# A change to a kernel

A Trainium2 kernel in raw Bass. Each change is traced through the code before it is run; then its result is given, and at the end why.

## The inputs

The reference program's inputs, by name, type and shape:

~~~text
x: float32 [32, 128, 1024]
ctx_4096: float32 [32, 128, 1024]
L0_xattn_Wq: float32 [64, 128]
L0_xattn_bq: float32 [64]
L0_xattn_Wk: float32 [64, 128]
L0_xattn_bk: float32 [64]
L0_xattn_Wv: float32 [128, 128]
L0_xattn_bv: float32 [128]
L0_ffn_weight: float32 [1024, 1024]
L0_ffn_bias: float32 [1024]
L0_ffn_gate_w: float32 [8, 1024]
L0_ffn_in_channel_scale: float32 [8, 1024]
L0_ffn_out_channel_scale: float32 [8, 1024]
L1_xattn_Wq: float32 [1024, 1024]
L1_xattn_bq: float32 [1024]
L1_xattn_Wk: float32 [1024, 1024]
L1_xattn_bk: float32 [1024]
L1_ffn_A: float32 [8, 16, 1024]
L1_ffn_B: float32 [8, 1024, 16]
L1_ffn_Wr: float32 [8, 1024]
L1_ffn_br: float32 [8]
~~~

## The kernel

This version passes the check below. Parts that the changes do not touch are left out, as marked.

~~~python
from contextlib import ExitStack
import concourse.bass as bass
from concourse import mybir
F32 = mybir.dt.float32
F32R = mybir.dt.float32r
ALU = mybir.AluOpType
ACT = mybir.ActivationFunctionType
AX_X = mybir.AxisListType.X
P = 128
HALF = 512
EPS = 1e-5
class Steps:
    def __init__(self, sem, per):
        self.sem, self.per = sem, per
    def begin(self, b):
        self.base, self.n = b * self.per, 0
    def chain(self, engine, instruction):
        self.n += 1
        instruction.then_inc(self.sem, 1)
        engine.wait_ge(self.sem, self.base + self.n)
    def end(self):
        assert self.n == self.per, (self.n, self.per)
def build(nc, x, ctx_, wq0, bq0, wk0, bk0, wv0, bv0, w_ffn, b_ffn, gate, ics, ocs,
          wq1, bq1, wk1, bk1, a1, b1, wr1, br1, out):
    NB, S, D = x.shape
    DQK = wq0.shape[0]
    E = gate.shape[0]
    R = a1.shape[1]
    HR = E * R
    T = D // P
    SCALE1 = float(D) ** -0.5
    LORA = 2.0 * E
    TS = T // 2
    assert S == P and HR == P and 2 * DQK == P and D == 2 * HALF
    top = ExitStack()
    with top:
        def sb(name, shape, dt=F32, stack=top):
            return stack.enter_context(nc.sbuf_tensor(name, shape, dt))
        def sem(name, stack=top):
            return stack.enter_context(nc.semaphore(name))
        ident = sb("ident", [P, P])
        ones = sb("ones", [P, T])
        minus_half = sb("minus_half", [P, 1])
        wqkT = sb("wqkT", [P, P])
        wvT = sb("wvT", [P, P])
        bqk_col = sb("bqk_col", [P, 1])
        bv_col = sb("bv_col", [P, 1])
        signT = sb("signT", [P, T, D], F32R)
        gateT = sb("gateT", [P, T, 32])
        fold = sb("fold", [P, E])
        ics3 = sb("ics3", [96, D], F32R)
        ocs3 = sb("ocs3", [96, D], F32R)
        bias_rows = sb("bias_rows", [P, D])
        with ExitStack() as before:
            wf_first = sb("wf_first", [P, TS, D], F32, before)
            wf_last = sb("wf_last", [P, T - TS, D], F32, before)
        m_hi = sb("m_hi", [P, T, D], F32R)
# ... lines 58 to 63 left out
        SLOTS = 8
        m_ring = sb("m_ring", [P, SLOTS, HALF], F32R)
        m_low = nc.dram_tensor("m_low", [2 * T, P, HALF], F32, kind="Internal").ap()
        key_bias = sb("key_bias", [P, T])
        query_bias = sb("query_bias", [P, D])
        bqbk = sb("bqbk", [P, 1])
        lowT = sb("lowT", [P, T, HR + E])
        bT_hi = sb("bT_hi", [P, D], F32R)
        bT_lo = sb("bT_lo", [P, D], F32R)
        br_rows = sb("br_rows", [P, E])
        with ExitStack() as tmp:
# ... lines 75 to 88 left out
            def of_tile(ft, of_split, of_whole):
                return of_split[:, ft, :, :] if ft < TS else of_whole[:, ft - TS, :, :]
# ... lines 91 to 98 left out
            bank = [tmp.enter_context(nc.psum_tensor(f"setup{i}", [P, HALF], F32)) for i in range(8)]
# ... lines 100 to 123 left out
            def low_stage(ft, cols):
                return m_lo_last[:, ft, cols] if ft < TS else m_hi[:, ft - TS, cols]
# ... lines 126 to 132 left out
            with nc.Block() as block:
                @block.sync
                def _(sp):
# ... lines 136 to 144 left out
                    for n, (kind, i) in enumerate(groups):
                        if kind == "m":
                            ft, h = f_order[i // 2], i % 2
                            sp.wait_ge(copied, sum(g[0] != "sign" for g in groups[:n + 1]))
                            sp.dma_start(m_low[h * T + ft],
                                         low_stage(ft, slice(h * HALF, (h + 1) * HALF)).bitcast(F32)).then_inc(m_stored[ft], 16)
                    for ft in range(T):
                        sp.wait_ge(m_stored[ft], 2 * 16)
                @block.gpsimd
                def _(pool):
                    nc.gpsimd.memset(ident[:, :], 0.0).then_inc(ident_made, 1)
                    pool.wait_ge(ident_made, 1)
                    nc.gpsimd.affine_select(out=ident[:, :], in_=ident[:, :], compare_op=ALU.not_equal, fill=1.0,
                                            base=0, pattern=[[-1, P]], channel_multiplier=1).then_inc(ident_made, 1)
                    nc.gpsimd.memset(ones[:, :], 1.0).then_inc(ones_made, 1)
                    nc.gpsimd.memset(minus_half[:, :], -0.5)
                    nc.gpsimd.memset(gateT[:, :, :], 0.0).then_inc(fold_made, 1)
# ... lines 162 to 167 left out
                def _(act):
                    act.dma_start(a_nat[:, :, :].rearrange("p t d -> p (t d)"),
                                  a1.rearrange("h r d -> (h r) d")).then_inc(low_in, 16)
                    for h in range(E):
                        act.dma_start(b_nat[:, :, h * R:(h + 1) * R],
                                      b1[h].rearrange("(t p) r -> p t r", p=P)).then_inc(low_in, 16)
                    act.dma_start(bq1_col[:, :], bq1.rearrange("(t p) -> p t", p=P), allow_slow_non_contiguous=True).then_inc(bias_in, 16)
                    act.dma_start(bk1_col[:, :], bk1.rearrange("(t p) -> p t", p=P), allow_slow_non_contiguous=True).then_inc(bias_in, 16)
                    n_small = 0
                    for dst, src in (
# ... lines 178 to 203 left out
                def _(dve):
                    def split_keys(n):
                        nat, lo = of_tile(f_order[n], wk_nat_split, wk_nat_whole), of_tile(f_order[n], wk_lo_split, wk_lo_whole)
                        dve.wait_ge(wk_in[n], 16)
                        nc.vector.tensor_copy(wk_hi[n % 2][:, :, :], nat).then_inc(wk_hi_made, 1)
                        dve.wait_ge(wk_hi_made, n + 1)
                        nc.vector.tensor_tensor(lo, nat, wk_hi[n % 2][:, :, :].bitcast(F32), ALU.subtract).then_inc(wk_lo_made, 1)
# ... lines 211 to 218 left out
                    for n, (kind, i) in enumerate(groups):
                        if kind == "sign":
                            continue
                        if (kind, i) == ("m", 0):
                            dve.wait_ge(bias_in, 2 * 16)
                            dve.wait_ge(zeroed, 4)
                            for parts, first, full in ((bq_parts, bq_first, bq1_col), (bk_parts, bk_first, bk1_col)):
                                nc.vector.tensor_copy(parts[:, :, 0], full[:, :]).then_inc(bias_split, 1)
                                nc.vector.tensor_copy(first[:, :, 0], full[:, :]).then_inc(bias_split, 1)
                            dve.wait_ge(bias_split, 4)
                            for parts, full in ((bq_parts, bq1_col), (bk_parts, bk1_col)):
# ... lines 230 to 280 left out
                def _(pe):
                    mm = nc.tensor.matmul
                    pe.wait_ge(ident_made, 2)
                    for n, (kind, i) in enumerate(groups):
                        if n >= 8:
                            by_act = groups[n - 8][0] == "sign"
                            pe.wait_ge(signed if by_act else copied,
                                       sum((g[0] == "sign") == by_act for g in groups[:n - 7]))
                        s = bank[n % 8]
# ... lines 290 to 337 left out
                        elif kind == "bq_rows":
                            lo = of_tile(f_order[i], wk_lo_split, wk_lo_whole)
                            pe.wait_ge(bias_split, 6)
                            for t in range(T):
                                mm(s[0:2, 0:P], bq_parts[:, t, :], wk_hi[i % 2][:, t, :], start=t == 0, stop=False)
                                last = mm(s[0:2, 0:P], bq_first[:, t, :], lo[:, t, :], start=False, stop=t == T - 1)
                        else:
                            pe.wait_ge(copied, sum(g[0] != "sign" for g in groups[:n - i]))
                            last = mm(s[:, :], ones[0:2, 0:1].to_broadcast([2, P]), bq_rows[:, i * HALF:(i + 1) * HALF],
                                      start=True, stop=True)
                        last.then_inc(filled, 1)
        with ExitStack() as shared_memory:
# ... lines 350 to 359 left out
        cT_hi = sb("cT_hi", [P, T, P], F32R)
        cT_lo = sb("cT_lo", [P, T, P], F32R)
        neg_max = sb("neg_max", [P, T])
        prob = [sb(f"prob{i}", [P, D]) for i in range(2)]
        p_hi = [sb(f"p_hi{i}", [P, D], F32R) for i in range(2)]
        p_lo = [sb(f"p_lo{i}", [P, D], F32R) for i in range(2)]
        p_sum = sb("p_sum", [P, D])
        x1 = sb("x1", [P, D])
        kw = x1
        kwT = sb("kwT", [P, T, P])
        den_inv = sb("den_inv", [P, T])
        den_rows = prob[0]
        unread = prob[1]
        res = sb("res", [P, D])
        xnT = sb("xnT", [P, T, P])
        oscale = sb("oscale", [P, D])
        c_val = sb("c_val", [P, D])
        stat = [sb(f"stat{i}", [P, 12]) for i in range(4)]
        mean_var = [sb(f"mean_var{i}", [P, 2]) for i in range(4)]
        neg_mean = [sb(f"neg_mean{i}", [P, 1]) for i in range(4)]
        var_eps = [sb(f"var_eps{i}", [P, 1]) for i in range(4)]
        rstd = [sb(f"rstd{i}", [P, 1]) for i in range(4)]
        shift = [sb(f"shift{i}", [P, 1]) for i in range(4)]
        logit = sb("logit", [P, E])
        r_max = [sb(f"r_max{i}", [P, 1]) for i in range(3)]
        r_bias = sb("r_bias", [P, 1])
        r_exp = [sb(f"r_exp{i}", [P, E]) for i in range(2)]
        r_sum = [sb(f"r_sum{i}", [P, 1]) for i in range(3)]
        r_inv = [sb(f"r_inv{i}", [P, 1]) for i in range(3)]
        route = sb("route", [P, E])
        route3 = sb("route3", [P, 96], F32R)
        route3T = sb("route3T", [96, P], F32R)
        key_sum = sb("key_sum", [P, 1])
        key_col = sb("key_col", [P, 1])
        xn_1 = xn_3 = p_sum
        xn_2 = oscale
        result = oscale
        attn = sb("attn", [P, P])
        gate_parts = attn
        attnT = sb("attnT", [P, P])
        low = sb("low", [P, HR])
        lowT_hi = sb("lowT_hi", [P, P], F32R)
        lowT_lo = sb("lowT_lo", [P, P], F32R)
        def psum(name, shape):
            return top.enter_context(nc.psum_tensor(name, shape, F32))
        scores = [psum(f"scores{i}", [P, D]) for i in range(2)]
        acc = psum("acc", [P, D])
        shared = [psum(f"shared{i}", [P, HALF]) for i in range(2)]
        const_made = sem("const_made")
        c_loaded = sem("c_loaded")
        xn_loaded = sem("xn_loaded")
        x1_loaded = sem("x1_loaded")
        val_loaded = sem("val_loaded")
        stored = sem("stored")
        var_ready = [sem(f"var_ready{i}") for i in range(4)]
        shift_ready = [sem(f"shift_ready{i}") for i in range(4)]
        normed = [sem(f"normed{i}") for i in range(4)]
        cT_done = sem("cT_done")
        qk_done = sem("qk_done")
        doubled = sem("doubled")
        v_done = sem("v_done")
        maxscores_done = sem("maxscores_done")
        kw_unit_done = sem("kw_unit_done")
        m_loaded = [sem(f"m_loaded{i}") for i in range(SLOTS)]
        max_turned = sem("max_turned")
        scores_done = sem("scores_done")
        pv_done = sem("pv_done")
        den_done = sem("den_done")
        den_turned = sem("den_turned")
        kwT_done = sem("kwT_done")
        xnT_done = [None] + [sem(f"xnT_done{i}") for i in (1, 2, 3)]
        gate_done = sem("gate_done")
        gate_parts_ready = sem("gate_parts_ready")
        route_done = sem("route_done")
        routeT_done = sem("routeT_done")
        iscale_done = sem("iscale_done")
        oscale_done = sem("oscale_done")
        ffn_done = sem("ffn_done")
        sc1_done = sem("sc1_done")
        attnT_done = sem("attnT_done")
        att_done = sem("att_done")
        low_done = sem("low_done")
        lowT_done = sem("lowT_done")
        out_done = sem("out_done")
# ... lines 444 to 456 left out
        p_lo_ready = sem("p_lo_ready")
        p_summed = sem("p_summed")
        den_inv_ready = sem("den_inv_ready")
        den_rows_ready = sem("den_rows_ready")
        x1_ready = sem("x1_ready")
        kwT_ready = sem("kwT_ready")
        key_col_ready = sem("key_col_ready")
        xnT_a_ready = [None] + [sem(f"xnT_a_ready{i}") for i in (1, 2, 3)]
# ... lines 465 to 478 left out
        x3_ready = sem("x3_ready")
# ... lines 480 to 491 left out
        KW_UNITS = (4, 5, 7, 8, 11, 12, 13, 14, 16)
        def half(h):
            return slice(h * HALF, (h + 1) * HALF)
        def tile4(buf, h):
            return buf[:, 4 * h:4 * h + 4, :].rearrange("p t c -> p (t c)")
        def nth(per, b, n):
            if isinstance(b, int):
                return max(0, per * min(b, NB - 1) + n)
            return b * per + n
        def iterations(engine, body):
            for k in range(3):
                body(k, True, k >= 1, k >= 2)
            with engine.Fori(3, NB) as k:
                body(k, True, True, True)
            body(NB, False, True, True)
            body(NB + 1, False, False, True)
        with nc.Block() as block:
            @block.sync
            def _(sp):
                def low_unit(u):
                    sp.dma_start(m_ring[:, u % SLOTS, :].bitcast(F32), m_low[u]).then_inc(m_loaded[u % SLOTS], 16)
                def body(k, prepare, attend, chain):
                    b, a, c = k, k - 1, k - 2
                    if chain:
# ... lines 516 to 550 left out
            def _(pool):
                def norm_scale(i, b):
                    pool.wait_ge(var_ready[i], nth(1, b, 1))
                    pool.wait_ge(normed[i], nth(2, b - 1, 2) if i == 3 else nth(1, b - 1, 1))
                    pool_norm[i].begin(b)
                    pool_norm[i].chain(pool, nc.gpsimd.tensor_tensor(rstd[i][:, :], var_eps[i][:, :], minus_half[:, :], ALU.pow))
                    nc.gpsimd.tensor_tensor(shift[i][:, :], neg_mean[i][:, :], rstd[i][:, :], ALU.mult).then_inc(shift_ready[i], 1)
                    pool_norm[i].end()
                def body(k, prepare, attend, chain):
                    b, a, c = k, k - 1, k - 2
                    if chain:
# ... lines 562 to 574 left out
            def _(act):
                def normalize(i, b, to, src):
                    act.wait_ge(shift_ready[i], nth(1, b, 1))
                    nc.scalar.activation(to[:, :], src[:, :], ACT.Identity, bias=shift[i][:, :],
                                         scale=rstd[i][:, :]).then_inc(normed[i], 1)
                def normalize_half(i, b, h, to, src):
                    act.wait_ge(shift_ready[i], nth(1, b, 1))
                    nc.scalar.activation(to[:, half(h)], src[:, half(h)], ACT.Identity, bias=shift[i][:, :],
                                         scale=rstd[i][:, :]).then_inc(normed[i], 1)
                def evict_den(a, h):
                    act.wait_ge(den_turned, nth(2, a, h + 1))
                    act.wait_ge(x1_ready, nth(2, a - 1, 2))
                    nc.scalar.activation(den_rows[:, half(h)], scores[1][:, half(h)], ACT.Identity).then_inc(den_rows_ready, 1)
                def transposed_half(i, c):
                    act.wait_ge(xnT_done[i], nth(2, c, 1))
                    nc.scalar.activation(tile4(xnT, 0), shared[0][:, :], ACT.Identity).then_inc(xnT_a_ready[i], 1)
                def body(k, prepare, attend, chain):
                    b, a, c = k, k - 1, k - 2
                    if chain:
# ... lines 594 to 597 left out
                        act.wait_ge(xnT_done[1], nth(2, c, 2))
                        nc.scalar.activation(tile4(xnT, 1), shared[1][:, :], ACT.Identity).then_inc(xnT_b_ready[1], 1)
                    if chain:
                        act.wait_ge(gate_done, nth(1, c, 1))
# ... lines 602 to 612 left out
                    if chain:
                        for h in range(2):
                            act.wait_ge(y_ready, nth(2, c, h + 1))
                            act.wait_ge(ffn_done, nth(2, c - 1, 2))
                            nc.scalar.activation(tile4(y_hi, h), tile4(xnT, h), ACT.Identity).then_inc(y_hi_ready, 1)
                    if chain:
                        for h in range(2):
                            act.wait_ge(oscale_done, nth(2, c, h + 1))
                            act.wait_ge(stored, nth(16, c - 1, 16))
                            nc.scalar.activation(oscale[:, half(h)], shared[h][:, :], ACT.Identity).then_inc(oscale_ready, 1)
                    if attend:
                        act.wait_ge(kw_unit_done, nth(16, a, 16))
                        nc.scalar.activation(kw[:, half(1)], acc[:, half(1)], ACT.Identity).then_inc(kw_ready, 1)
                    for s in range(T):
                        if chain and s == 1:
                            act.wait_ge(key_col_ready, nth(1, c, 1))
                        if attend:
                            act.wait_ge(scores_done, nth(8, a, s + 1))
                            act.wait_ge(p_lo_ready, nth(8, a, s - 1))
                            act.wait_ge(p_summed, nth(7, a, (-1, 0, 1)[s] if s < 3 else s - 2))
                            nc.scalar.activation(prob[s % 2][:, :], scores[s % 2][:, :], ACT.Exp).then_inc(exp_ready, 1)
                        if chain and s == 4:
                            act.wait_ge(y_lo_ready, nth(2, c, 2))
                            transposed_half(2, c)
                        if attend:
                            act.wait_ge(exp_ready, nth(8, a, s + 1))
                            act.wait_ge(pv_done, nth(8, a, s - 1))
                            nc.scalar.activation(p_hi[s % 2][:, :], prob[s % 2][:, :], ACT.Identity).then_inc(p_hi_ready, 1)
                        if chain and s == 3:
                            act.wait_ge(x2_ready, nth(2, c, 2))
                            normalize(2, c, xn_2, res)
                        if chain and s == 6:
                            act_chain.begin(c)
                            act.wait_ge(s_max_ready, nth(1, c, 1))
                            act_chain.chain(act, nc.scalar.activation(r_bias[:, :], r_max[1][:, :], ACT.Identity, scale=SCALE1))
                            act_chain.end()
                            act.wait_ge(attnT_done, nth(1, c - 1, 1))
                            nc.scalar.activation(attn[:, :], shared[0][:, 0:P], ACT.Exp, bias=r_bias[:, :], scale=SCALE1,
                                                 accum_out=r_sum[1][:, :]).then_inc(attn_ready, 1)
                        if prepare and s == 6:
                            normalize(0, b, xn, xn)
                        if chain and s == 6:
                            act.wait_ge(attnT_done, nth(1, c, 1))
                            act.wait_ge(att_done, nth(2, c - 1, 2))
                            nc.scalar.activation(attnT[:, :], shared[1][:, 0:P], ACT.Identity).then_inc(attnT_ready, 1)
                    if prepare:
                        for h in range(2):
                            act.wait_ge(qk_done, nth(2, b, h + 1))
                            nc.scalar.activation(q_hl[0:DQK, half(h)], scores[0][0:DQK, half(h)], ACT.Identity,
                                                 bias=bqk_col[0:DQK, :]).then_inc(q_hi_ready, 1)
                            nc.scalar.activation(k_hh[DQK:P, half(h)], scores[0][DQK:P, half(h)], ACT.Identity,
                                                 bias=bqk_col[DQK:P, :]).then_inc(k_hi_ready, 1)
                    if prepare:
                        act.wait_ge(cT_done, nth(2, b, 1))
                        act.wait_ge(kw_unit_done, nth(16, b - 1, 16))
# ... lines 668 to 680 left out
                    if prepare:
                        act.wait_ge(v_done, nth(2, b, 1))
                        act.wait_ge(pv_done, nth(8, b - 1, 8))
                        nc.scalar.activation(tile4(v_hi, 0), scores[1][:, half(0)], ACT.Identity).then_inc(v_hi_ready, 1)
                        act.wait_ge(v_done, nth(2, b, 2))
                        nc.scalar.activation(tile4(v_hi, 1), scores[1][:, half(1)], ACT.Identity).then_inc(v_hi_ready, 1)
                    if chain:
                        act.wait_ge(l_max_ready, nth(1, c, 1))
# ... lines 689 to 695 left out
            def _(dve):
# ... lines 697 to 702 left out
                def statistics_first(i, b, src):
                    dve.wait_ge(shift_ready[i], nth(1, b - 1, 1))
                    nc.vector.bn_stats(stat[i][:, 0:6], src[:, half(0)])
                def statistics_rest(steps, i, src):
                    steps.chain(dve, nc.vector.bn_stats(stat[i][:, 6:12], src[:, half(1)]))
                    nc.vector.memset(var_eps[i][:, :], EPS)
                    steps.chain(dve, nc.vector.bn_aggr(mean_var[i][:, :], stat[i][:, :]))
                    nc.vector.tensor_scalar(neg_mean[i][:, :], mean_var[i][:, 0:1], -1.0, None, ALU.mult)
                    nc.vector.tensor_tensor(var_eps[i][:, :], mean_var[i][:, 1:2], var_eps[i][:, :], ALU.add).then_inc(var_ready[i], 1)
                def statistics(steps, i, b, src):
                    statistics_first(i, b, src)
                    statistics_rest(steps, i, src)
                def row_maximum(a, t):
                    dve.wait_ge(maxscores_done, nth(8, a, t + 1))
                    dve.wait_ge(max_turned, nth(1, a - 1, 1))
                    nc.vector.tensor_reduce(neg_max[:, t:t + 1], scores[t % 2][:, :], AX_X, ALU.max,
                                            negate=True).then_inc(row_max, 1)
                def transposed_half(i, c):
                    dve.wait_ge(xnT_done[i], nth(2, c, 2))
                    nc.vector.tensor_copy(tile4(xnT, 1), shared[1][:, :]).then_inc(xnT_b_ready[i], 1)
                def key_remainder(b, h):
                    dve.wait_ge(k_hi_ready, nth(2, b, h + 1))
                    nc.vector.scalar_tensor_tensor(k_l1[DQK:P, half(h)], scores[0][DQK:P, half(h)], bqk_col[DQK:P, :],
                                                   k_hh[DQK:P, half(h)].bitcast(F32), ALU.add,
                                                   ALU.subtract).then_inc(k_ready, 1)
                def x1_half(a, h):
                    dve.wait_ge(den_rows_ready, nth(2, a, h + 1))
                    dve_attend.chain(dve, nc.vector.tensor_tensor(den_rows[:, half(h)], acc[:, half(h)], den_rows[:, half(h)], ALU.mult))
                    nc.vector.scalar_tensor_tensor(x1[:, half(h)], den_rows[:, half(h)], bv_col[:, :], x1[:, half(h)],
                                                   ALU.add, ALU.add).then_inc(x1_ready, 1)
                def y_remainder(c, h):
                    dve.wait_ge(y_hi_ready, nth(2, c, h + 1))
                    dve.wait_ge(ffn_done, nth(2, c - 1, 2))
                    nc.vector.tensor_tensor(tile4(y_lo, h), tile4(xnT, h), tile4(y_hi, h).bitcast(F32),
                                            ALU.subtract).then_inc(y_lo_ready, 1)
                def keys_turned(a, h):
                    dve.wait_ge(sc1_done, nth(1, a - 1, 1))
                    dve.wait_ge(kwT_done, nth(2, a, 2 - h))
                    nc.vector.tensor_tensor(kwT[:, 4 * h:4 * h + 4, :], shared[h][:, :].rearrange("p (t c) -> p t c", t=4),
                                            key_bias[:, 4 * h:4 * h + 4].unsqueeze(2).to_broadcast([P, 4, P]),
                                            ALU.add).then_inc(kwT_ready, 1)
                def half_of_x2(c, h):
                    dve.wait_ge(ffn_done, nth(2, c, h + 1))
                    dve.wait_ge(oscale_ready, nth(2, c, h + 1))
                    dve_chain.chain(dve, nc.vector.tensor_tensor(oscale[:, half(h)], shared[h][:, :], oscale[:, half(h)], ALU.mult))
                    nc.vector.tensor_tensor(res[:, half(h)], res[:, half(h)], oscale[:, half(h)], ALU.add).then_inc(x2_ready, 1)
                def body(k, prepare, attend, chain):
# ... lines 750 to 758 left out
                    if chain:
                        dve.wait_ge(route_done, nth(1, c, 1))
                        nc.vector.tensor_reduce(r_max[0][:, :], shared[0][:, P:P + E], AX_X, ALU.max,
                                                negate=True).then_inc(r_max_ready, 1)
                    if attend:
                        row_maximum(a, 3)
# ... lines 765 to 776 left out
                    if chain:
                        for h in range(2):
                            dve.wait_ge(iscale_done, nth(2, c, h + 1))
                            nc.vector.tensor_tensor(tile4(xnT, h), tile4(xnT, h), shared[h][:, :], ALU.mult).then_inc(y_ready, 1)
                    if attend:
                        row_maximum(a, 6)
# ... lines 783 to 788 left out
                    if attend:
                        dve.wait_ge(max_turned, nth(1, a, 1))
                        for h in range(2):
                            nc.vector.tensor_tensor(
                                q_m[0:T, half(h)].rearrange("r (t j) -> r t j", t=4),
                                scores[0][0:T, 0:P].unsqueeze(1).to_broadcast([T, 4, P]),
                                ident[0:T, 4 * h:4 * h + 4].unsqueeze(2).to_broadcast([T, 4, P]),
                                ALU.mult).then_inc(max_ready, 1)
                    if chain:
                        dve.wait_ge(val_loaded, nth(16, c, 16))
                        dve.wait_ge(sc1_done, nth(1, c - 1, 1))
                        dve_chain.chain(dve, nc.vector.tensor_tensor_reduce(
                            out=unread[:, :], in0=c_val[:, :], in1=query_bias[:, :], scale=1.0, scalar=0.0,
                            op0=ALU.mult, op1=ALU.add, accum_out=key_sum[:, :]))
                        nc.vector.tensor_tensor(key_col[:, :], key_sum[:, :], bqbk[:, :], ALU.add).then_inc(key_col_ready, 1)
                        dve.wait_ge(biased, nth(1, c, 1))
                    for s in range(T):
                        if attend:
                            dve.wait_ge(p_hi_ready, nth(8, a, s + 1))
                            dve.wait_ge(pv_done, nth(8, a, s - 1))
                            nc.vector.tensor_tensor(p_lo[s % 2][:, :], prob[s % 2][:, :], p_hi[s % 2][:, :].bitcast(F32),
                                                    ALU.subtract).then_inc(p_lo_ready, 1)
                            if s == 1:
                                dve.wait_ge(xnT_done[1], nth(2, c, 2))
                                dve.wait_ge(den_done, nth(1, a - 1, 1))
                                nc.vector.tensor_tensor(p_sum[:, :], prob[0][:, :], prob[1][:, :], ALU.add).then_inc(p_summed, 1)
                            if s >= 2:
                                dve.wait_ge(p_summed, nth(7, a, s - 1))
                                nc.vector.tensor_tensor(p_sum[:, :], p_sum[:, :], prob[s % 2][:, :], ALU.add).then_inc(p_summed, 1)
                        if chain and s == 0:
                            half_of_x2(c, 0)
                        if chain and s == 1:
                            half_of_x2(c, 1)
                            dve.wait_ge(x2_ready, nth(2, c, 2))
                            statistics(dve_chain, 2, c, res)
                        if chain and s == 3:
                            transposed_half(2, c)
                        if prepare and s == 3:
                            dve.wait_ge(xn_loaded, nth(16, b, 16))
                            dve_prepare.begin(b)
                            statistics(dve_prepare, 0, b, xn)
                            dve_prepare.end()
                        if chain and s == 4:
                            dve.wait_ge(sc1_done, nth(1, c, 1))
                            nc.vector.tensor_reduce(r_max[1][:, :], shared[0][:, 0:P], AX_X, ALU.max,
                                                    negate=True).then_inc(s_max_ready, 1)
                        if attend and s in (4, 6):
                            keys_turned(a, (6 - s) // 2)
                        if chain and s == 6:
                            dve.wait_ge(attn_ready, nth(1, c, 1))
                            dve_chain.chain(dve, nc.vector.reciprocal(r_inv[1][:, :], r_sum[1][:, :]))
                    if chain:
                        for h in (1, 0):
                            dve.wait_ge(att_done, nth(2, c, 2 - h))
                            nc.vector.scalar_tensor_tensor(res[:, half(h)], shared[h][:, :], r_inv[1][:, :], res[:, half(h)],
                                                           ALU.mult, ALU.add).then_inc(x3_ready, 1)
                    if chain:
                        dve.wait_ge(x3_ready, nth(2, c, 2))
                        statistics(dve_chain, 3, c, res)
                    if attend:
                        dve.wait_ge(den_done, nth(1, a, 1))
                        dve.wait_ge(den_turned, nth(2, a - 1, 2))
                        nc.vector.reciprocal(den_inv[:, :], scores[1][:, 0:T * T].rearrange("p (t e) -> p t e", t=T)[:, :, 0]
                                             ).then_inc(den_inv_ready, 1)
                    if prepare:
                        for h in range(2):
                            dve.wait_ge(q_hi_ready, nth(2, b, h + 1))
                            nc.vector.scalar_tensor_tensor(q_hl[DQK:P, half(h)], scores[0][0:DQK, half(h)], bqk_col[0:DQK, :],
                                                           q_hl[0:DQK, half(h)].bitcast(F32), ALU.add,
                                                           ALU.subtract).then_inc(q_ready, 1)
                        for h in range(2):
                            dve.wait_ge(cT_hi_ready, nth(2, b, h + 1))
                            nc.vector.tensor_tensor(tile4(cT_lo, h), shared[h][:, :], tile4(cT_hi, h).bitcast(F32),
                                                    ALU.subtract).then_inc(cT_lo_ready, 1)
                    if attend:
                        dve.wait_ge(pv_done, nth(8, a, 8))
                        dve.wait_ge(x1_loaded, nth(16, a, 16))
                        x1_half(a, 0)
                    if chain:
                        transposed_half(3, c)
                    if attend:
                        x1_half(a, 1)
                    if attend:
                        dve.wait_ge(x1_ready, nth(2, a, 2))
                        statistics_first(1, a, x1)
                    if chain:
                        dve.wait_ge(low_done, nth(1, c, 1))
                        dve_chain.chain(dve, nc.vector.tensor_tensor(logit[:, :], shared[0][:, HR:HR + E], br_rows[:, :], ALU.add))
                        nc.vector.tensor_reduce(r_max[2][:, :], logit[:, :], AX_X, ALU.max, negate=True).then_inc(l_max_ready, 1)
                    if attend:
                        statistics_rest(dve_attend, 1, x1)
                        dve_attend.end()
                    if chain:
                        dve.wait_ge(l_exp_ready, nth(1, c, 1))
                        dve.wait_ge(lowT_done, nth(1, c - 1, 1))
                        nc.vector.tensor_tensor(low[:, :].rearrange("p (h r) -> p h r", h=E),
                                                shared[0][:, 0:HR].rearrange("p (h r) -> p h r", h=E),
                                                r_exp[1][:, :].unsqueeze(2).to_broadcast([P, E, R]), ALU.mult).then_inc(low_ready, 1)
                        nc.vector.reciprocal(r_inv[2][:, :], r_sum[2][:, :]).then_inc(lora_scale_ready, 1)
                    if prepare:
                        key_remainder(b, 0)
                    if chain:
# ... lines 891 to 911 left out
            def _(pe):
                mm = nc.tensor.matmul
                pe.wait_ge(const_made, 4)
                def transposes(h, src, semaphore):
                    for j in range(4):
                        t = 4 * h + j
                        last = nc.tensor.transpose(shared[h][:, j * P:(j + 1) * P], src[:, t * P:(t + 1) * P], ident[:, :])
                    last.then_inc(semaphore, 1)
                def values(h, a):
                    pe.wait_ge(den_rows_ready, nth(2, a, h + 1))
                    for t in range(4 * h, 4 * h + 4):
                        last = mm(scores[1][:, t * P:(t + 1) * P], xn[:, t * P:(t + 1) * P], wvT[:, :], start=True, stop=True)
                    last.then_inc(v_done, 1)
                def query_scores(a, t):
                    if t == 0:
                        pe.wait_ge(q_ready, nth(2, a, 2))
                        pe.wait_ge(k_ready, nth(2, a, 2))
                        pe.wait_ge(doubled, nth(32, a, 32))
                    elif t == 1:
                        pe.wait_ge(v_ready, nth(2, a, 2))
                    else:
                        pe.wait_ge(row_max, nth(8, a, t - 1))
                    for h in range(2):
                        last = mm(scores[t % 2][:, half(h)], q_hl[:, t * P:(t + 1) * P], k_hh[:, half(h)], start=True, stop=True)
                    last.then_inc(maxscores_done, 1)
                def keys_through_queries(a, units):
                    for u in units:
                        h, f = u // T, u % T
                        if u == 0:
                            pe.wait_ge(x1_ready, nth(2, a - 1, 2))
                            pe.wait_ge(cT_hi_ready, nth(2, a, 2))
                            pe.wait_ge(cT_lo_ready, nth(2, a, 2))
                        mm(acc[:, half(h)], cT_hi[:, f, :], m_hi[:, f, half(h)], start=f == 0, stop=False)
                        mm(acc[:, half(h)], cT_lo[:, f, :], m_hi[:, f, half(h)], start=False, stop=False)
                        pe.wait_ge(m_loaded[u % SLOTS], nth(32, a, 16 * (u // SLOTS + 1)))
                        mm(acc[:, half(h)], cT_hi[:, f, :], m_ring[:, u % SLOTS, :], start=False,
                           stop=f == T - 1).then_inc(kw_unit_done, 1)
                def out_scale(c, h):
                    pe.wait_ge(y_ready, nth(2, c, h + 1))
                    mm(shared[h][:, :], route3T[:, :], ocs3[:, half(h)], start=True, stop=True).then_inc(oscale_done, 1)
                def feed_forward(h, fs):
                    for f in fs:
                        mm(shared[h][:, :], y_hi[:, f, :], signT[:, f, half(h)], start=f == 0, stop=False)
                        last = mm(shared[h][:, :], y_lo[:, f, :], signT[:, f, half(h)], start=False, stop=f == T - 1)
                    if f == T - 1:
                        last.then_inc(ffn_done, 1)
                def key_scores(a, s):
                    if s == 0:
                        pe.wait_ge(max_ready, nth(2, a, 2))
                    elif s == 1:
                        pe.wait_ge(row_max, nth(8, a, 8))
                    else:
                        pe.wait_ge(exp_ready, nth(8, a, s - 1))
                    for h in range(2):
                        mm(scores[s % 2][:, half(h)], k_hh[:, s * P:(s + 1) * P], q_hl[:, half(h)], start=True, stop=False)
                        last = mm(scores[s % 2][:, half(h)], k_l1[:, s * P:(s + 1) * P], q_m[:, half(h)], start=False, stop=True)
                    last.then_inc(scores_done, 1)
                def weigh_values(a, s):
                    if s == 0:
                        pe.wait_ge(kw_ready, nth(2, a, 2))
                        pe.wait_ge(v_ready, nth(2, a, 2))
                    pe.wait_ge(p_hi_ready, nth(8, a, s + 1))
                    pe.wait_ge(p_lo_ready, nth(8, a, s + 1))
                    for v, p, first, end in ((v_hi, p_hi, s == 0, False), (v_lo, p_hi, False, False), (v_hi, p_lo, False, s == T - 1)):
                        for h in range(2):
                            last = mm(acc[:, half(h)], v[:, s, :], p[s % 2][:, half(h)], start=first, stop=end)
                    last.then_inc(pv_done, 1)
                def body(k, prepare, attend, chain):
                    b, a, c = k, k - 1, k - 2
                    for t in range(T):
# ... lines 982 to 997 left out
                        if chain and t == 4:
                            pe.wait_ge(route_ready, nth(1, c, 1))
                            nc.tensor.transpose(shared[1][0:96, 0:P], route3[:, :].bitcast(F32), ident[:, :]).then_inc(routeT_done, 1)
                        if chain and t == 5:
                            pe.wait_ge(routeT_ready, nth(1, c, 1))
# ... lines 1003 to 1013 left out
                        if chain and t == 2:
                            pe.wait_ge(gate_parts_ready, nth(1, c, 1))
                            mm(shared[0][:, P:P + E], gate_parts[:, :], fold[:, :], start=True, stop=True).then_inc(route_done, 1)
                        if chain and t == 6:
                            out_scale(c, 1)
                    if attend:
                        pe.wait_ge(row_max, nth(8, a, 8))
                        nc.tensor.transpose(scores[0][0:T, 0:P], neg_max[:, :], ident[:, :]).then_inc(max_turned, 1)
                    if chain:
                        pe.wait_ge(y_lo_ready, nth(2, c, 1))
# ... lines 1024 to 1035 left out
                    for s in range(T):
# ... lines 1037 to 1042 left out
                        if chain and s == 4:
                            pe.wait_ge(xnT_a_ready[2], nth(1, c, 1))
                            pe.wait_ge(xnT_b_ready[2], nth(1, c, 1))
                            pe.wait_ge(kwT_ready, nth(2, c, 2))
                            pe.wait_ge(key_col_ready, nth(1, c, 1))
                            for f in range(T):
                                mm(shared[0][:, 0:P], xnT[:, f, :], kwT[:, f, :], start=f == 0, stop=False)
                            mm(shared[0][:, 0:P], key_col[:, :].to_broadcast([P, P]), ident[:, :], start=False,
                               stop=True).then_inc(sc1_done, 1)
                        if attend and s == 4:
                            transposes(1, kw, kwT_done)
                        if chain and s == 6:
                            pe.wait_ge(attn_ready, nth(1, c, 1))
                            pe.wait_ge(kwT_ready, nth(2, a, 1))
                            nc.tensor.transpose(shared[1][:, 0:P], attn[:, :], ident[:, :]).then_inc(attnT_done, 1)
                        if attend and s == 6:
                            transposes(0, kw, kwT_done)
                        if chain and s == 7:
                            pe.wait_ge(attnT_ready, nth(1, c, 1))
                            pe.wait_ge(val_loaded, nth(16, c, 16))
                            mm(shared[1][:, :], attnT[:, :], c_val[:, half(1)], start=True, stop=True).then_inc(att_done, 1)
                            pe.wait_ge(kwT_ready, nth(2, a, 2))
                            mm(shared[0][:, :], attnT[:, :], c_val[:, half(0)], start=True, stop=True).then_inc(att_done, 1)
                        if prepare and s == 7:
                            pe.wait_ge(c_loaded, nth(16, b, 16))
                            pe.wait_ge(exp_ready, nth(8, a, 7))
                            for h in range(2):
                                mm(scores[0][:, half(h)], wqkT[:, :], c_in[:, half(h)], start=True, stop=True).then_inc(qk_done, 1)
                        if attend and s == 7:
                            pe.wait_ge(p_summed, nth(7, a, 7))
                            pe.wait_ge(exp_ready, nth(8, a, 8))
                            for t in range(T):
                                last = mm(scores[1][:, t * T:(t + 1) * T], p_sum[:, t * P:(t + 1) * P], ones[:, :], start=True, stop=True)
                            last.then_inc(den_done, 1)
                        if prepare and s == 7:
                            pe.wait_ge(x3_ready, nth(2, c, 2))
                            for h in range(2):
                                transposes(h, c_in, cT_done)
                        if attend:
                            weigh_values(a, s)
                    if attend:
                        pe.wait_ge(den_inv_ready, nth(1, a, 1))
                        for h in range(2):
                            for j in range(4):
                                t = 4 * h + j
                                last = nc.tensor.transpose(scores[1][:, t * P:(t + 1) * P],
                                                           den_inv[:, t:t + 1].to_broadcast([P, P]), ident[:, :])
                            last.then_inc(den_turned, 1)
                    if chain:
                        for h in range(2):
                            pe.wait_ge(normed[3], nth(2, c, h + 1))
                            pe.wait_ge(cT_lo_ready, nth(2, b, h + 1))
                            transposes(h, xn_3, xnT_done[3])
                    if prepare:
                        pe.wait_ge(normed[0], nth(1, b, 1))
                        values(0, a)
                        values(1, a)
                    if chain:
                        pe.wait_ge(xnT_a_ready[3], nth(1, c, 1))
                        pe.wait_ge(xnT_b_ready[3], nth(1, c, 1))
                        for f in range(T):
                            last = mm(shared[0][:, 0:HR + E], xnT[:, f, :], lowT[:, f, :], start=f == 0, stop=f == T - 1)
                        last.then_inc(low_done, 1)
                    if prepare:
                        keys_through_queries(b, range(0, 3))
                    if chain:
                        pe.wait_ge(low_ready, nth(1, c, 1))
                        nc.tensor.transpose(shared[1][:, 0:P], low[:, :], ident[:, :]).then_inc(lowT_done, 1)
                    if prepare:
                        keys_through_queries(b, range(3, KW_UNITS[0]))
                    if chain:
                        pe.wait_ge(lowT_hi_ready, nth(1, c, 1))
                        mm(shared[0][:, :], lowT_hi[:, :], bT_hi[:, half(0)], start=True, stop=False)
                        mm(shared[0][:, :], lowT_hi[:, :], bT_lo[:, half(0)], start=False, stop=False)
                        pe.wait_ge(lowT_lo_ready, nth(1, c, 1))
                        mm(shared[0][:, :], lowT_lo[:, :], bT_hi[:, half(0)], start=False, stop=True).then_inc(out_done, 1)
                        mm(shared[1][:, :], lowT_hi[:, :], bT_hi[:, half(1)], start=True, stop=False)
                        mm(shared[1][:, :], lowT_hi[:, :], bT_lo[:, half(1)], start=False, stop=False)
                        mm(shared[1][:, :], lowT_lo[:, :], bT_hi[:, half(1)], start=False, stop=True).then_inc(out_done, 1)
                iterations(pe, body)
_INS = ['x', 'ctx_4096', 'L0_xattn_Wq', 'L0_xattn_bq', 'L0_xattn_Wk', 'L0_xattn_bk', 'L0_xattn_Wv', 'L0_xattn_bv',
        'L0_ffn_weight', 'L0_ffn_bias', 'L0_ffn_gate_w', 'L0_ffn_in_channel_scale', 'L0_ffn_out_channel_scale',
        'L1_xattn_Wq', 'L1_xattn_bq', 'L1_xattn_Wk', 'L1_xattn_bk', 'L1_ffn_A', 'L1_ffn_B', 'L1_ffn_Wr', 'L1_ffn_br']
def kernel(**inputs):
# ... lines 1127 to 1132 left out
    for name in _INS:
        a = np.ascontiguousarray(inputs[name])
        arrays[f"in_{name}"] = a
        args.append(nc.dram_tensor(f"in_{name}", a.shape, mybir.dt.from_np(a.dtype), kind="ExternalInput").ap())
    args.append(nc.dram_tensor("out_x", inputs["x"].shape, mybir.dt.float32, kind="ExternalOutput").ap())
# ... lines 1138 to 1140 left out
~~~

## The check

Each version is built for the chip and then run in the instruction-level simulator with its race detector on. The run must end, and the outputs must be finite and agree with the reference within bounds. A version can fail by a data race, a semaphore race, a deadlock, NaN or inf, wrong values, a read of memory that it has not written, or a refusal by the build. The simulator fills memory that was never written with NaN and refuses most reads of bytes that still belong to an earlier tile. The race detector takes semaphore waits and drains, with what follows from them, as order. Queue order serves between TensorE's matmuls and transposes, except in the row-tile case below; on another engine it does not order a compute instruction's write after an earlier compute instruction's read, whatever the distance. It also counts as data races, when nothing orders them, two engines on one PSUM bank and 32-partition quadrant, reads included; two matmuls from different row tiles of one tiling mode into one bank and quadrant; and two Pool instructions in which different Q7 cores both read or both write the same 16 partitions, the cores being counted from each operand's start partition. A wait on an engine's compute instruction covers its earlier compute instructions. Most reads of SBUF or PSUM bytes last written under another tensor's name are refused, padding included.

## Change 1, to the kernel above

~~~diff
--- before.py
+++ after.py
@@ -39,7 +39,7 @@
         def sem(name, stack=top):
             return stack.enter_context(nc.semaphore(name))
         ident = sb("ident", [P, P])
-        ones = sb("ones", [P, T])
+        ones = sb("ones", [P, 32])
         minus_half = sb("minus_half", [P, 1])
         wqkT = sb("wqkT", [P, P])
         wvT = sb("wvT", [P, P])
@@ -372,6 +372,7 @@
         unread = prob[1]
         res = sb("res", [P, D])
         xnT = sb("xnT", [P, T, P])
+        den_wide = xnT[:, 0:2, :].rearrange("p t c -> p (t c)")
         oscale = sb("oscale", [P, D])
         c_val = sb("c_val", [P, D])
         stat = [sb(f"stat{i}", [P, 12]) for i in range(4)]
@@ -397,7 +398,7 @@
         attn = sb("attn", [P, P])
         gate_parts = attn
         attnT = sb("attnT", [P, P])
-        low = sb("low", [P, HR])
+        low = attn
         lowT_hi = sb("lowT_hi", [P, P], F32R)
         lowT_lo = sb("lowT_lo", [P, P], F32R)
         def psum(name, shape):
@@ -425,6 +426,8 @@
         scores_done = sem("scores_done")
         pv_done = sem("pv_done")
         den_done = sem("den_done")
+        den_wide_ready = sem("den_wide_ready")
+        den_cols_done = sem("den_cols_done")
         den_turned = sem("den_turned")
         kwT_done = sem("kwT_done")
         xnT_done = [None] + [sem(f"xnT_done{i}") for i in (1, 2, 3)]
@@ -629,7 +632,7 @@
                         if attend:
                             act.wait_ge(scores_done, nth(8, a, s + 1))
                             act.wait_ge(p_lo_ready, nth(8, a, s - 1))
-                            act.wait_ge(p_summed, nth(7, a, (-1, 0, 1)[s] if s < 3 else s - 2))
+                            act.wait_ge(p_summed, nth(6, a, (0, 0, 1)[s] if s < 3 else s - 2))
                             nc.scalar.activation(prob[s % 2][:, :], scores[s % 2][:, :], ACT.Exp).then_inc(exp_ready, 1)
                         if chain and s == 4:
                             act.wait_ge(y_lo_ready, nth(2, c, 2))
@@ -725,6 +728,12 @@
                     nc.vector.scalar_tensor_tensor(k_l1[DQK:P, half(h)], scores[0][DQK:P, half(h)], bqk_col[DQK:P, :],
                                                    k_hh[DQK:P, half(h)].bitcast(F32), ALU.add,
                                                    ALU.subtract).then_inc(k_ready, 1)
+                def denominators_inverse(a):
+                    dve.wait_ge(den_cols_done, nth(1, a, 1))
+                    dve.wait_ge(den_turned, nth(2, a - 1, 2))
+                    nc.vector.reciprocal(den_inv[:, :].rearrange("p (g j) -> p g j", j=2),
+                                         scores[1][:, half(1)][:, 0:2 * P].rearrange("p (j g r) -> p g j r", j=2, g=4)[:, :, :, 0]
+                                         ).then_inc(den_inv_ready, 1)
                 def x1_half(a, h):
                     dve.wait_ge(den_rows_ready, nth(2, a, h + 1))
                     dve_attend.chain(dve, nc.vector.tensor_tensor(den_rows[:, half(h)], acc[:, half(h)], den_rows[:, half(h)], ALU.mult))
@@ -812,8 +821,8 @@
                                 dve.wait_ge(xnT_done[1], nth(2, c, 2))
                                 dve.wait_ge(den_done, nth(1, a - 1, 1))
                                 nc.vector.tensor_tensor(p_sum[:, :], prob[0][:, :], prob[1][:, :], ALU.add).then_inc(p_summed, 1)
-                            if s >= 2:
-                                dve.wait_ge(p_summed, nth(7, a, s - 1))
+                            if 2 <= s < T - 1:
+                                dve.wait_ge(p_summed, nth(6, a, s - 1))
                                 nc.vector.tensor_tensor(p_sum[:, :], p_sum[:, :], prob[s % 2][:, :], ALU.add).then_inc(p_summed, 1)
                         if chain and s == 0:
                             half_of_x2(c, 0)
@@ -847,15 +856,18 @@
                         statistics(dve_chain, 3, c, res)
                     if attend:
                         dve.wait_ge(den_done, nth(1, a, 1))
-                        dve.wait_ge(den_turned, nth(2, a - 1, 2))
-                        nc.vector.reciprocal(den_inv[:, :], scores[1][:, 0:T * T].rearrange("p (t e) -> p t e", t=T)[:, :, 0]
-                                             ).then_inc(den_inv_ready, 1)
+                        nc.vector.tensor_copy(den_wide, scores[1][:, 0:2 * P]).then_inc(den_wide_ready, 1)
                     if prepare:
                         for h in range(2):
+                            if attend and h == 1:
+                                denominators_inverse(a)
                             dve.wait_ge(q_hi_ready, nth(2, b, h + 1))
                             nc.vector.scalar_tensor_tensor(q_hl[DQK:P, half(h)], scores[0][0:DQK, half(h)], bqk_col[0:DQK, :],
                                                            q_hl[0:DQK, half(h)].bitcast(F32), ALU.add,
                                                            ALU.subtract).then_inc(q_ready, 1)
+                    if attend and not prepare:
+                        denominators_inverse(a)
+                    if prepare:
                         for h in range(2):
                             dve.wait_ge(cT_hi_ready, nth(2, b, h + 1))
                             nc.vector.tensor_tensor(tile4(cT_lo, h), shared[h][:, :], tile4(cT_hi, h).bitcast(F32),
@@ -1069,15 +1081,23 @@
                             for h in range(2):
                                 mm(scores[0][:, half(h)], wqkT[:, :], c_in[:, half(h)], start=True, stop=True).then_inc(qk_done, 1)
                         if attend and s == 7:
-                            pe.wait_ge(p_summed, nth(7, a, 7))
+                            pe.wait_ge(p_summed, nth(6, a, 6))
                             pe.wait_ge(exp_ready, nth(8, a, 8))
-                            for t in range(T):
-                                last = mm(scores[1][:, t * T:(t + 1) * T], p_sum[:, t * P:(t + 1) * P], ones[:, :], start=True, stop=True)
+                            for p, first in ((p_sum, True), (prob[1], False)):
+                                for g in range(4):
+                                    last = mm(scores[1][32 * g:32 * g + 32, 0:2 * P], ones[:, :], p[:, g * 2 * P:(g + 1) * 2 * P],
+                                              start=first, stop=not first, tile_position=(0, 32 * g))
                             last.then_inc(den_done, 1)
                         if prepare and s == 7:
                             pe.wait_ge(x3_ready, nth(2, c, 2))
                             for h in range(2):
                                 transposes(h, c_in, cT_done)
+                        if attend and s == 7:
+                            pe.wait_ge(den_wide_ready, nth(1, a, 1))
+                            for j in range(2):
+                                last = nc.tensor.transpose(scores[1][:, HALF + j * P:HALF + (j + 1) * P],
+                                                           den_wide[:, j * P:(j + 1) * P], ident[:, :])
+                            last.then_inc(den_cols_done, 1)
                         if attend:
                             weigh_values(a, s)
                     if attend:
~~~

### Trace

1. Hunks in order.
- `ones` grows from [P, T] to [P, 32].
- `den_wide` is a view of `xnT[:, 0:2, :]`, [128, 256] fp32.
- `low` becomes an alias of `attn` ([P, P], HR == P).
- New semaphores `den_wide_ready`, `den_cols_done`.
- ACT exp wait on `p_summed`: 6 per item, counts (0, 0, 1, s-2).
- New DVE `denominators_inverse`: reads `scores[1]` columns 512..767, writes `den_inv`.
- DVE `p_sum` adds stop at s = 6.
- DVE copies `scores[1][:, 0:256]` into `den_wide`; the reciprocal moves into the `q_hl` loop, or after it when not `prepare`.
- PE: eight column-tiled matmuls on `p_sum` and `prob[1]` into `scores[1]` columns 0..255; two transposes of `den_wide` into columns 512..767.

2. `ones`. The Pool `memset(ones[:, :], 1.0)` fills all 32 columns, and the setup use `ones[0:2, 0:1]` stays in range. As stationary operand it is [128, 32] fp32 against a moving fp32 [128, 256].

3. `p_summed` counts. Increments come at s = 1..6, six per item; the add at s yields count s. The DVE wait `nth(6, a, s - 1)` names the previous add. ACT at s overwrites `prob[s % 2]`, last summed at s-2 (for s=2, at s=1): s=2 needs count 1, s=3 needs 1, s=7 needs 5, matching the tuple and s-2. At s=0 and 1 the wait is 6a, the whole previous item. PE waits `nth(6, a, 6)` plus `exp_ready` 8, so `p_sum` (s=0..6) and `prob[1]` (s=7) are both complete. For a=0 the values are 0..6, for a=1 6..12. The counts agree.

4. New matmuls. Is each group's `start` safe? Group g writes partitions 32g..32g+31 of the first bank of `scores[1]`, 256 fp32 columns. The Trainium skill, "PSUM — Partial Sum Buffer", states that a first matmul clears written-bits over its bank only on the quadrants it writes, and that different column tiles may share a bank. All four tiles have row position 0 and `tile_position=(0, 32 * g)` equals the output's start partition. So each quadrant gets the `p_sum` column sums, then adds those of `prob[1]`. The earlier reader of `scores[1]`, the exp at s=7, is covered by `exp_ready` 8.

5. New PE read of `prob[1]`. Who writes it next? DVE's `tensor_tensor_reduce` into `unread` in the next trip follows DVE's wait on `den_done` `nth(1, a, 1)`. ACT's exp at s=1 of item a+1 waits `scores_done`, an increment of a later PE instruction, which covers the den matmuls. The concurrent ACT and DVE accesses to `prob[1]` at s=7 are reads of SBUF. The read is fenced.

6. Layout. `den_wide[32g+r, c]` is the denominator of query 256g + c. Transpose j gives `out[p, j*128 + 32g + r]` = denominator of query 256g + 128j + p, tile t = 2g + j. The reciprocal reads `(j g r)` at r=0 in order g, j and writes `den_inv` as `(g j)`, index 2g + j. For g=0,j=1: t=1; for g=3,j=1: t=7. The values match the old ones.

7. Deadlock? PE waits `den_wide_ready` before `weigh_values(a, 7)`. DVE reaches the copy after waiting on `att_done` and `den_done`, both issued by PE earlier, and `p_hi_ready` 8 from ACT, which needs `pv_done` 6 only. `denominators_inverse` needs `den_cols_done`, issued before PE's `den_inv_ready` wait. In trip 0 (`attend` false) it is skipped; in trip NB the `not prepare` branch runs it; one increment per item. No cycle forms.

8. Banks of `scores[1]`. DVE reads the first bank, then PE writes the second after `den_wide_ready`, DVE reads it after `den_cols_done`, and the `den_turned` transposes write both after `den_inv_ready`, which covers both DVE reads. Each handover has its wait.

9. `den_wide` inside `xnT`. Earlier accesses in trip k: ACT `transposed_half(2, c)` and the PE `sc1` matmuls. DVE waited `sc1_done` `nth(1, c, 1)` at s=4, and PE waited `xnT_a_ready[2]` before those matmuls, so the copy follows them. ACT's `y_hi` read precedes `xnT_a_ready[2]`; DVE's own `y_remainder` read is covered through ACT's wait on `y_lo_ready` `nth(2, c, 2)`. In trip 1 (`chain` false) nothing printed has touched `xnT`, and the copy writes the bytes before PE reads them under the same name. The next write, ACT's `transposed_half(3, c)`, waits `xnT_done[3]`, which PE increments after the `den_wide` transposes; its call is in lines left out. In trip 2, the first-half write for norm 1 would likewise follow `xnT_done[1]`; that line is left out too.

10. `low = attn`: write after earlier reads. `attn` is also `gate_parts`. DVE writes `low` after `l_exp_ready`, `lowT_done` (c-1) and, earlier, `low_done` `nth(1, c, 1)`. `low_done` is a PE increment after the `attnT_done` transpose and the `route_done` matmul, so both PE reads are covered, and ACT's write of `attn` is covered by DVE's `attn_ready` wait at s=6.

11. `low = attn`: next writes after PE's `transpose(shared[1][:, 0:P], low ...)` for c. The `attn` exp of c+1 follows ACT's waits on `scores_done` or `xnT_done[2]` of that trip, later PE increments. The `gate_parts` write for c+1 is in lines left out. It copies a PE result; the printed ACT line `act.wait_ge(gate_done, nth(1, c, 1))` and the earlier `xnT_done[1]` wait are on PE increments of trip k+1, after the `lowT_done` transpose of trip k in PE order. The PE read of `low` follows `low_ready`, and `gate_parts` and `attn` are each rewritten before their reads.

12. Removed block. It held the `den_done` wait (kept for the copy) and the `den_turned` (a-1) wait, which moved with the write of `den_inv`. The dropped s=7 wait on `p_summed` guarded only the dropped add. The next item's s=1 write of `p_sum` still waits `den_done` `nth(1, a - 1, 1)`, which follows PE's wait for count 6.

13. DVE neighbours. The copy sits after `statistics(dve_chain, 3, ...)`, sharing no bytes with it. The reciprocal sits between the two `q_hl` instructions, reading `scores[1]` with a single PSUM input. Does ACT touch that bank meanwhile? `evict_den` waits `den_turned`, and the `v_hi` evictions wait `v_done`, both later. ACT's `q_hl`/`k_hh` work uses `scores[0]`. SBUF use shrinks, since `low` frees 512 bytes and `ones` adds 96.

14. Weighing. Counts, index mapping and bank handovers hold, and no printed line yields a fault. The riskiest new access is DVE's write of `den_wide` into `xnT`, closed by `dve.wait_ge(sc1_done, nth(1, c, 1))` before it and by `xnT_done[3]` after the PE reads. The unprinted `gate_parts` writer and the fp32 column-tiled matmul carry the remaining uncertainty. The version should pass.

Verdict before the run: it passes the check (chance of passing: 77 in 100).

### Result

The version failed with a data race.

~~~text
PsumBankConflict: PSUM bank conflict (core 0): PE WRITE(shared0) and the earlier DVE READ(shared0) both use PSUM bank 6, partitions 0-31, and nothing orders them: the earlier instruction is DVE instruction #143 and engine PE is only synchronized with DVE instructions through #142.
Prior Instruction I-2291 : DVE TensorTensor wait:S[kwT_done]>=2 out=[dt.float32@kwT_set:[[1024, 128], [1, 512]]] in=[dt.float32@shared0_set:[[512, 128], [1, 512]], dt.float32@key_bias_set:[[8, 128], [1, 4], [0, 128]]] op=AluOpType.add  update:S[kwT_ready]++1
Current Instruction I-3387 :  PE Matmult wait:S[x3_ready]>=0 out=[dt.float32@shared0_set:[[512, 128], [1, 128]]] in=[dt.float32@ident_set:[[128, 128], [1, 128]], dt.float32@c_in_set:[[1024, 128], [1, 128]]] start_tensor_calc=True stop_tensor_calc=True is_transpose=True tile_size=(128, 128) tile_position=(0, 0) 
~~~

## Trying a fix

PE's `c_in` transpose into `shared[0]` is unordered against DVE #143, the `kwT` add that reads `shared[0]` after `kwT_done` 2: `keys_turned(a, 0)` at s=6. The wait printed, `x3_ready` at 0, belongs to trip 1, where c=-1 and `nth` gives 0. With `chain` false, the `kwT_ready` wait before the `att_done` matmul is skipped too. Before the change, PE's `p_summed` wait for 7 named DVE's s=7 add, after `keys_turned(a, 0)`. The wait for 6 names the s=6 add, just before it: #142. The later `p_lo_ready` wait in `weigh_values` follows the transposes. A repair must make PE wait for both `kwT` reads; the transposes are the place, as the denominator matmuls do not touch `shared`. Later trips have the `kwT_ready` wait before the `att_done` matmul and the `x3_ready` wait.

~~~diff
--- before.py
+++ after.py
@@ -1091,4 +1091,5 @@
                         if prepare and s == 7:
                             pe.wait_ge(x3_ready, nth(2, c, 2))
+                            pe.wait_ge(kwT_ready, nth(2, a, 2))
                             for h in range(2):
                                 transposes(h, c_in, cT_done)
~~~

In trip 1 the new wait asks for `kwT_ready` 2, the increment of the very read in the message. In trip 0 it asks for 0. DVE reaches that increment at s=6 on `kwT_done` 2 and `p_hi_ready` 7, neither of which needs the blocked transposes, so no cycle arises. What remains is a second fault in the `den_wide` copy, the column-tiled matmuls or the left-out writers of `gate_parts` and `xn_3`; the printed waits speak against one. Chance of passing: 85 in 100.

The patched version passed the check.

The run confirms that the patch cures the race in the simulator; the patched version was not run on a chip. The added wait names the increment of the conflicting read itself, and the change is kept whole. The first of trip 1's `c_in` transposes writes the bank that the read uses, so the patch gives up no overlap that was allowed. Moving these transposes below the `den_wide_ready` wait, whose copy DVE issues after `keys_turned(a, 0)`, is another place; no run tested it.

## Why change 1 failed

By the check's rule, a wait on an engine's compute instruction covers its earlier compute instructions, never its later ones; lowering the count by one step therefore removed the protection that the old wait gave by the way.

A chip could be harmed too, if the two accesses overlap in time (not run): the Trainium skill, "PSUM — Partial Sum Buffer", states that a TensorE write and a VectorE read on one bank and quadrant at once raise an error and mostly corrupt the read.

The trace in hindsight. Step 3 checked the lowered PE wait only for the data it delivers: "PE waits `nth(6, a, 6)` plus `exp_ready` 8, so `p_sum` (s=0..6) and `prob[1]` (s=7) are both complete." It did not ask what else the old wait ordered, and step 1 did not list this wait. Step 12, "The dropped s=7 wait on `p_summed` guarded only the dropped add", looked at DVE's own wait and left out what the dropped add's increment fenced for PE.

Listing the DVE instructions between the s=6 and s=7 adds would have shown the read of `shared[0]`, and following PE's next write there trip by trip would have shown the trip without a guard. No step checked the order of accesses to `shared[0]`, and the printed lines yield this race, so step 14's "no printed line yields a fault" is false. Its claim that the bank handovers hold rests on step 8, which looked at `scores[1]` alone; the handover of `shared[0]` did not hold. The counts of step 3 and the index mapping of step 6 hold, and the patched version keeps both.

To carry over. When a change makes a wait name an earlier instruction of the producing engine, list that engine's instructions after the new target, up to and including the old one, and find what orders each against the conflicting accesses that the waiter, or an engine that waits on it, makes later. Do this per trip, including prologue trips where a conditional stage and its waits are skipped or clamp to 0.
